# A change to a kernel

A Trainium2 kernel in raw Bass. Each change is traced through the code before it is run; then its result is given, and at the end why.

## The inputs

From the reference program:

~~~python
kernel_name = 'mk_cond_resid_d4_seqx_r4_5d671f'
~~~

The reference program's inputs, by name, type and shape:

~~~text
x: float32 [128, 64, 1024]
cond_128: float32 [128, 128]
fside_S_0: float32 [64]
L0_cond_weight: float32 [64, 16, 9]
L0_cond_c_weight: float32 [64, 128]
L1_cond_W0: float32 [128, 128]
L1_cond_b0: float32 [128]
L1_cond_W1: float32 [128, 128]
L1_cond_b1: float32 [128]
L1_cond_W2: float32 [128, 8]
L1_cond_b2: float32 [8]
L1_cond_weight: float32 [8, 64, 64, 1]
L1_cond_bias_k: float32 [8, 64]
L2_cond_W0: float32 [128, 128]
L2_cond_b0: float32 [128]
L2_cond_W1: float32 [128, 128]
L2_cond_b1: float32 [128]
L2_cond_W2: float32 [128, 8]
L2_cond_b2: float32 [8]
L2_cond_weight: float32 [8, 64, 64, 1]
L2_cond_bias_k: float32 [8, 64]
L3_cond_W0: float32 [128, 128]
L3_cond_b0: float32 [128]
L3_cond_W1: float32 [128, 128]
L3_cond_b1: float32 [128]
L3_cond_W2: float32 [128, 8]
L3_cond_b2: float32 [8]
L3_cond_weight: float32 [8, 64, 64, 1]
L3_cond_bias_k: float32 [8, 64]
~~~

## The kernel

This version passes the check below. Lines that stand in the diff are not repeated here, as marked.

~~~python
from contextlib import ExitStack
import numpy as np
import concourse.bass as bass
from concourse import mybir
F32 = mybir.dt.float32
F32R = mybir.dt.float32r
ALU = mybir.AluOpType
ACT = mybir.ActivationFunctionType
AX_X = mybir.AxisListType.X
B, C, L = 128, 64, 1024
G, CG = 4, 16
TAPS, PAD = 9, 4
# ... lines 13 to 18 stand in the diff
D = 128
K = 8
KR = K + 1
PARTS = 4
NL = 3
N = S * J
NH = C // 2
# ... lines 26 to 45 stand in the diff
        def sem(name):
            return ctx.enter_context(nc.semaphore(name))
# ... lines 48 to 70 stand in the diff
        recip = sb("recip", [B, NL])
        att = sb("att", [B, NL, K])
        att_pad = sb("att_pad", [B, NL, 128], F32R)
        att_parts = att_pad[:, :, 0:PARTS * KR].rearrange("b n (t k) -> b n t k", t=PARTS)
        att_t = sb("att_t", [128, NL, B], F32R)
        vrow = sb("vrow", [B, C])
# ... lines 77 to 89 stand in the diff
        a21_dup = sb("a21_dup", [128, 2, PR, G, 2, CG])
# ... lines 91 to 98 stand in the diff
        x_in = [sem("x_in0"), sem("x_in1")]
        stored = [sem("stored0"), sem("stored1")]
        ones_set, toep_set, zeros_set = sem("ones_set"), sem("toep_set"), sem("zeros_set")
        hid1_ps, hid1_set, hid2_ps, hid2_set = sem("hid1_ps"), sem("hid1_set"), sem("hid2_ps"), sem("hid2_set")
        c0_ps, c0_set = sem("c0_ps"), sem("c0_set")
        logit_ps, centred, exp_set, att_set = sem("logit_ps"), sem("centred"), sem("exp_set"), sem("att_set")
        softmax_chain, bias_chain = sem("softmax_chain"), sem("bias_chain")
# ... lines 106 to 126 stand in the diff
        block = ctx.enter_context(nc.Block())
        @block.sync
        def _(sp):
            def load(q, par):
                sp.dma_start(x_sb[:, par].rearrange("p g s j -> p (g s j)"),
                             x_h[bass.ds(q * 128, 128), :]).then_inc(x_in[par], 16)
            def store(q, par):
                sp.wait_ge(out_act, 2 * q + 2)
# ... lines 135 to 167 stand in the diff
            pool.wait_ge(parts_zero, 1)
            nc.gpsimd.memset(att_parts[:, :, 0::2, K:KR].bitcast(F32), 1.0).then_inc(parts_zero, 1)
# ... lines 170 to 219 stand in the diff
                              start=True, stop=True)
# ... lines 221 to 226 stand in the diff
                              a21_dup[:, par, pr].rearrange("p g r i -> p (g r i)"), a3_diag[:, par, pr, :],
                              start=True, stop=True)
# ... lines 229 to 236 stand in the diff
                v_hi, v_lo = y_hi[:, par, :, s, :], y_lo[:, par, :, s, :]
                o = mix_ps[s % 2][:, :].rearrange("p (h j) -> p h j", h=QP)
                mm(o, m_hi, v_hi, start=True, stop=False)
                mm(o, m_lo, v_hi, start=False, stop=False)
                mm(o, m_hi, v_lo, start=False, stop=True).then_inc(mix_done, 1)
            pe.wait_ge(net_in, 32)
            pe.wait_ge(ones_set, 2)
            for n in range(NL):
                last = mm(bank[4][:, B * n:B * n + B], w0[:, n, :], cond, start=True, stop=True)
            last.then_inc(hid1_ps, 1)
# ... lines 247 to 266 stand in the diff
                    pe.wait_ge(c0_set, 2)
                else:
                    pe.wait_ge(vcol_set, n)
                mm(bank[5][:, :], vcol[:], mixrow[:, n, :], start=True, stop=True).then_inc(prod_ps, 1)
            def bias_turn(n):
                pe.wait_ge(vrow_set, n + 1)
# ... lines 273 to 282 stand in the diff
            for t in range(NTAB):
                n, c = divmod(t, TG)
                if t >= len(t_bank):
                    pe.wait_ge(tab_act, t - len(t_bank) + 1)
                    pe.wait_ge(tab_dve, dve_banks(t - len(t_bank) + 1))
                for i in range(NG):
# ... lines 289 to 298 stand in the diff
                    bias_products(1)
                if t == BIAS_TURNS[1]:
                    bias_turn(1)
                if t == BIAS_PRODUCTS[1]:
                    bias_products(2)
# ... lines 304 to 309 stand in the diff
            mix(0, 0, 0)
            pe.wait_ge(vcol_set, NL)
            mix(0, 0, 1)
# ... lines 313 to 337 stand in the diff
                for pr in range(PR):
                    src = pair_ps[:, C * pr:C * pr + C].rearrange("p (g o i) -> p g o i", g=G, o=1)
                    nc.scalar.activation(a21_dup[:, par, pr], src.to_broadcast([128, G, 2, CG]),
                                         ACT.Copy).then_inc(a21_set, 1)
            def mix_high(q, par):
                act.wait_ge(mixf_set, 2 * q + 2)
                nc.scalar.activation(mix_hi[:, par].rearrange("p s n -> p (s n)"),
                                     mix_f[:].rearrange("p a r o -> p (a r o)"), ACT.Copy).then_inc(mixhi_set, 1)
            def finish(q, it, par, s):
                act.wait_ge(mix_done, 4 * q + s + 1)
                if s == 0:
                    wait(act, stored[par], 16 * it)
                nc.scalar.activation(out_sb[:, par, s, :], mix_ps[s % 2][:, :], ACT.Identity,
                                     bias=beta[:, bass.ds(S * q + s, 1)]).then_inc(out_act, 1)
            act.wait_ge(hid1_ps, 1)
# ... lines 353 to 373 stand in the diff
                for half in range(1 if shared(t) else 2):
                    src = t_bank[t % 3][C * half:C * half + C, :].rearrange("m (i p h) -> m p i h", i=NG, h=2)
                    at = NH * half + NG * c
                    for h in range(2):
                        last = nc.scalar.activation(table[n][C * h:C * h + C, :, at:at + NG],
                                                    src[:, :, :, h], ACT.Copy)
                last.then_inc(tab_act, 1)
# ... lines 381 to 426 stand in the diff
                for r in range(2):
                    nc.vector.tensor_scalar(mix_f[:, :, r, :], src, parity[:, r:r + 1], None,
                                            ALU.mult).then_inc(mixf_set, 1)
            def mix_low(q, par):
                dve.wait_ge(mixhi_set, q + 1)
                nc.vector.tensor_tensor(mix_lo[:, par].rearrange("p s n -> p (s n)"),
                                        mix_f[:].rearrange("p a r o -> p (a r o)"),
                                        mix_hi[:, par].rearrange("p s n -> p (s n)").bitcast(F32),
                                        ALU.subtract).then_inc(mixlo_set, 1)
            def finish(q, it, par, s):
                dve.wait_ge(mix_done, 4 * q + s + 1)
                if s == 1:
                    wait(dve, stored[par], 16 * it)
                nc.vector.tensor_scalar(out_sb[:, par, s, :], mix_ps[s % 2][:, :],
                                        beta[:, bass.ds(S * q + s, 1)], None, ALU.add).then_inc(out_dve, 1)
            def bias_sum(n):
                dve.wait_ge(prod_ps, n + 1)
                if n == 0:
                    dve.wait_ge(att_set, 1)
                for k in range(K):
                    if n + k:
                        dve.wait_ge(bias_chain, n * K + k)
                    ins = nc.vector.scalar_tensor_tensor(
                        out=vrow[:], in0=bank[5][:, C * k:C * k + C], scalar=att[:, n, k:k + 1], in1=vrow[:],
                        op0=ALU.mult, op1=ALU.add).then_inc(bias_chain, 1)
                dve.wait_ge(bias_chain, n * K + K)
                if n < NL - 1:
                    nc.vector.tensor_copy(top[:, 0:1], vrow[:, 0:1]).then_inc(vrow_set, 1)
# ... lines 455 to 474 stand in the diff
            dve.wait_ge(softmax_chain, 1)
            nc.vector.tensor_tensor(expo[:], logits, top[:].unsqueeze(2).to_broadcast([B, NL, K]),
                                    ALU.subtract).then_inc(centred, 1)
            dve.wait_ge(exp_set, 1)
            nc.vector.tensor_reduce(total[:], expo[:], AX_X, ALU.add).then_inc(softmax_chain, 1)
            dve.wait_ge(softmax_chain, 2)
            nc.vector.reciprocal(recip[:], total[:]).then_inc(softmax_chain, 1)
            dve.wait_ge(softmax_chain, 3)
            nc.vector.tensor_tensor(att[:], expo[:], recip[:].unsqueeze(2).to_broadcast([B, NL, K]),
                                    ALU.mult).then_inc(att_set, 1)
            dve.wait_ge(parts_zero, 2)
            dve.wait_ge(att_set, 1)
            twice = att[:].unsqueeze(2).to_broadcast([B, NL, 2, K])
            high = att_parts[:, :, 0::2, 0:K]
            nc.vector.tensor_copy(high, twice).then_inc(parts_set, 1)
# ... lines 490 to 499 stand in the diff
                src = t_bank[t % 3][C:2 * C, :].rearrange("m (i p h) -> m p i h", i=NG, h=2)
                at = NH + NG * c
                for h in range(2):
                    last = nc.vector.tensor_copy(table[n][C * h:C * h + C, :, at:at + NG], src[:, :, :, h])
                last.then_inc(tab_dve, 1)
            t_bank = [bank[4], bank[6], bank[7]]
# ... lines 506 to 561 stand in the diff
    eye = np.eye(C, dtype=f)
    def table_rows(w, m_is_out):
        w = np.concatenate([w, eye[None]])
        w = w if m_is_out else w.transpose(0, 2, 1)
        return w.reshape(KR, C, 2, NH).transpose(0, 3, 2, 1)
    def pack(parts, widths):
        parts = [np.asarray(parts[n]).reshape(-1, w) for n, w in widths.items()]
        rows = max(len(p) for p in parts)
        return np.concatenate([np.pad(p, ((0, rows - len(p)), (0, 0))) for p in parts], 1)
    ws = [a[p + "weight"].reshape(K, C, C) for p in mixes]
    net = {
        "cond": a["cond_128"].T,
        "w0": np.stack([a[p + "W0"] for p in mixes], 1),
        "w1": np.stack([a[p + "W1"] for p in mixes], 1),
        "w2": np.stack([a[p + "W2"] for p in mixes], 1),
# ... lines 577 to 589 stand in the diff
                                  biask[None]]),
        "mats": np.stack([table_rows(w, n == 0) for n, w in enumerate(ws)], 1).reshape(KR * CH, CW),
    }
    nc = bacc.Bacc("TRN2", target_bir_lowering=False, num_devices=1)
    sent, args = {}, []
    for name, v in arrays.items():
        v = np.ascontiguousarray(v)
        sent[f"in_{name}"] = v
        args.append(nc.dram_tensor(f"in_{name}", v.shape, mybir.dt.from_np(v.dtype), kind="ExternalInput").ap())
    args.append(nc.dram_tensor("out", (NQ * 128, S * QP * J), F32, kind="ExternalOutput").ap())
    cond_resid_kernel(nc, *args)
    got = run_bass_kernel_spmd(nc, [sent], core_ids=[0]).results[0]["out"]
    return got.reshape(NQ, G, 2, CG, S, QP, J).transpose(0, 4, 1, 3, 6, 5, 2).reshape(B, C, L)
~~~

## The check

Each version is built for the chip and then run in the instruction-level simulator with its race detector on. The run must end, and the outputs must be finite and agree with the reference within bounds. A version can fail by a data race, a semaphore race, a deadlock, NaN or inf, wrong values, a read of memory that it has not written, or a refusal by the build. The simulator fills memory that was never written with NaN and refuses most reads of bytes that still belong to an earlier tile.

## Change 1, to the kernel above

~~~diff
--- before.py
+++ after.py
@@ -13,6 +13,7 @@
 PH = 8
 J = L // PH
 QP = PH // 2
+JX = J + 1
 S = 4
 NQ = B // S
 PR = S // 2
@@ -26,20 +27,22 @@
 NG = 4
 TG = NH // NG
 NTAB = NL * TG
-BIAS_TURNS = (6, 14)
-BIAS_PRODUCTS = (8, 16)
+BIAS_TURNS = (5, 13)
+BIAS_PRODUCTS = (7, 15)
+CONV_AFTER = {3: (1, 0), 6: (1, 1), 9: (1, 2), 12: (1, 3), 16: (2, 0), 20: (2, 1)}
 CH = 12
 CW = NL * NH * 2 * C // CH
-NET = dict(cond=B, w0=NL * D, b01=2 * NL, cw=C, fcol=1, w1=NL * D, w2=NL * K, ident=128, parity=2)
+NET = dict(cond=B, w0=NL * D, b01=2 * NL, cw=C, fcol=1, w1=NL * D, w2=NL * K)
+KEPT = dict(ident=128, parity=2)
 ROW = dict(frow=C, b2=NL * K)
-TOEP = dict(toep=2 * G * QP * 32, eye_tap=QP * 32)
+TOEP = dict(toep=2 * G * 128, eye_tap=2 * 128)
 def columns(tile, widths):
     out, at = {}, 0
     for name, n in widths.items():
         out[name] = tile[:, at:at + n]
         at += n
     return out
-def cond_resid_kernel(nc, x_h, net_h, row_h, toep_h, mixrow_h, mats_h, out_h):
+def cond_resid_kernel(nc, x_h, net_h, kept_h, row_h, toep_h, mixrow_h, mats_h, out_h):
     with ExitStack() as ctx:
         def sb(name, shape, dt=F32):
             return ctx.enter_context(nc.sbuf_tensor(name, shape, dt))
@@ -48,23 +51,23 @@
         bank = [ctx.enter_context(nc.psum_tensor(f"bank{i}", [128, 512], F32)) for i in range(8)]
         conv_ps, mix_ps = bank[0:4], bank[4:6]
         pair_ps, comp_ps = bank[6], bank[7]
-        net = sb("net", [128, sum(NET.values())])
+        table = [sb(f"table{n}", [128, B // 2, C]) for n in range(NL)]
+        early = columns(table[2][:].rearrange("p b c -> p (b c)"), dict(net=sum(NET.values()), mixrow=NL * K * C))
+        net = early["net"]
+        mixrow = early["mixrow"][0:C + 1].rearrange("p (n m) -> p n m", n=NL)
+        kept = sb("kept", [128, sum(KEPT.values())])
         row = sb("row", [1, sum(ROW.values())])
-        toep_all = sb("toep_all", [128, sum(TOEP.values())])
         part = columns(net, NET)
-        cond, cw, ident, parity = part["cond"], part["cw"], part["ident"], part["parity"]
+        cond, cw = part["cond"], part["cw"]
+        ident, parity = columns(kept, KEPT).values()
         w0, w1, w2 = (part[n].rearrange("p (n m) -> p n m", n=NL) for n in ("w0", "w1", "w2"))
         b01 = part["b01"].rearrange("p (t n) -> p t n", t=2)
         fcol = part["fcol"][0:C, :]
         frow, b2 = columns(row, ROW).values()
-        toep, eye_tap = columns(toep_all, TOEP).values()
-        toep = toep.rearrange("p (d g h m) -> p d g h m", d=2, g=G, h=QP)
-        mixrow = sb("mixrow", [C + 1, NL, K * C])
-        mats_hi = sb("mats_hi", [KR * CH, CW], F32R)
+        toep_hi = sb("toep_hi", [128, 2, G, 128], F32R)
+        toep_lo = sb("toep_lo", [128, 2, G, 128], F32R)
         mixtab = sb("mixtab", [128, NL, NH, 2 * C], F32R)
         ones = sb("ones", [1, B])
-        hid1 = sb("hid1", [D, NL, B])
-        hid2 = sb("hid2", [D, NL, B])
         top = sb("top", [B, NL])
         expo = sb("expo", [B, NL, K])
         total = sb("total", [B, NL])
@@ -77,13 +80,20 @@
         vcol = sb("vcol", [C + 1, B])
         vdup = sb("vdup", [B, G, 2, CG])
         beta = sb("beta", [128, B])
-        table = [sb(f"table{n}", [128, B // 2, C]) for n in range(NL)]
-        x_sb = sb("x_sb", [128, 2, G, S, J])
+        x_sb = sb("x_sb", [128, 2, G, S, JX])
+        x_hi = sb("x_hi", [128, 2, G, S, JX], F32R)
+        x_lo = sb("x_lo", [128, 2, G, S, JX], F32R)
+        conv_sb = sb("conv_sb", [128, 2, G, N])
+        out_sb = sb("out_sb", [128, 2, S, QP * J])
+        y_sb, y_hi, y_lo = (mixtab[:, n].rearrange("p (r h s) j -> p r h s j", r=2, h=QP) for n in range(NL))
+        y_sb = y_sb.bitcast(F32)
         mats = x_sb[:, 1].rearrange("p g s j -> p (g s j)")[0:KR * CH, 0:CW]
-        y_hi = sb("y_hi", [128, 2, QP, S, J], F32R)
-        y_lo = sb("y_lo", [128, 2, QP, S, J], F32R)
-        out_sb = sb("out_sb", [128, 2, S, QP * J])
+        mats_hi = conv_sb[:, 1].rearrange("p g n -> p (g n)")[0:KR * CH, 0:CW].bitcast(F32R)
         mats_lo = out_sb[:, 0].rearrange("p s n -> p (s n)")[0:KR * CH, 0:CW].bitcast(F32R)
+        second = columns(out_sb[:, 1].rearrange("p s n -> p (s n)"), dict(TOEP, hid1=NL * B, hid2=NL * B))
+        toep, eye_tap = second["toep"], second["eye_tap"]
+        toep_all = out_sb[:, 1].rearrange("p s n -> p (s n)")[:, 0:sum(TOEP.values())]
+        hid1, hid2 = (second[n].rearrange("p (n b) -> p n b", n=NL) for n in ("hid1", "hid2"))
         a1_pair = sb("a1_pair", [128, 2, PR, C])
         a2_diag = sb("a2_diag", [128, 2, PR, 2 * C])
         a3_diag = sb("a3_diag", [128, 2, PR, 2 * C])
@@ -91,8 +101,8 @@
         mix_f = sb("mix_f", [128, S * G, 2, CG])
         mix_hi = sb("mix_hi", [128, 2, S, 128], F32R)
         mix_lo = sb("mix_lo", [128, 2, S, 128], F32R)
-        net_in, toep_in, mats_in, mixrow_in, tab_in = (
-            sem(n) for n in ("net_in", "toep_in", "mats_in", "mixrow_in", "tab_in"))
+        net_in, kept_in, toep_in, mats_in, mixrow_in, tab_in = (
+            sem(n) for n in ("net_in", "kept_in", "toep_in", "mats_in", "mixrow_in", "tab_in"))
         mats_hi_set, mats_lo_set, parts_zero, parts_set = (
             sem(n) for n in ("mats_hi_set", "mats_lo_set", "parts_zero", "parts_set"))
         mixtab_zero = sem("mixtab_zero")
@@ -106,21 +116,18 @@
         att_t_ps, att_t_set = sem("att_t_ps"), sem("att_t_set")
         prod_ps, vrow_set, vcol_ps, vcol_set = sem("prod_ps"), sem("vrow_set"), sem("vcol_ps"), sem("vcol_set")
         tab_ps, tab_act, tab_dve = sem("tab_ps"), sem("tab_act"), sem("tab_dve")
-        conv_done, hi_done, lo_done = sem("conv_done"), sem("hi_done"), sem("lo_done")
+        toep_hi_set, toep_lo_set = sem("toep_hi_set"), sem("toep_lo_set")
+        xhi_set, xlo_set, conv_done, conv_out = (sem(n) for n in ("xhi_set", "xlo_set", "conv_done", "conv_out"))
+        moved = [sem("moved0"), sem("moved1")]
+        yhi_set, ylo_set, a3_in = sem("yhi_set"), sem("ylo_set"), sem("a3_in")
         pair_in, a21_ps, a21_set, comp_done = sem("pair_in"), sem("a21_ps"), sem("a21_set"), sem("comp_done")
         mixf_set, mixhi_set, mixlo_set = sem("mixf_set"), sem("mixhi_set"), sem("mixlo_set")
         mix_done, out_act, out_dve = sem("mix_done"), sem("out_act"), sem("out_dve")
         def shared(t):
-            return t % 3 != 2
+            return t % 4 != 3
         def dve_banks(t):
             return sum(shared(u) for u in range(t))
         PEEL = 4
-        def steps(eng, step, first=0, last=NQ):
-            for q in range(first, PEEL):
-                step(q, q // 2, q % 2)
-            with eng.Fori(PEEL // 2, last // 2) as it:
-                for par in range(2):
-                    step(2 * it + par, it, par)
         def wait(eng, s, value):
             if not isinstance(value, int) or value > 0:
                 eng.wait_ge(s, value)
@@ -135,33 +142,57 @@
                 sp.wait_ge(out_dve, 2 * q + 2)
                 sp.dma_start(out_h[bass.ds(q * 128, 128), :],
                              out_sb[:, par].rearrange("p s n -> p (s n)")).then_inc(stored[par], 16)
-            sp.dma_start(net[:], net_h).then_inc(net_in, 16)
+            def move(q, par, g):
+                if g == 0:
+                    wait(sp, ylo_set, q - 1)
+                sp.wait_ge(conv_out, 4 * q + g + 1)
+                sp.dma_start(y_sb[32 * g:32 * g + 32, par].rearrange("p h s j -> p h (s j)"),
+                             conv_sb[:, par, g, :]).then_inc(moved[par], 16)
+            sp.dma_start(net, net_h).then_inc(net_in, 16)
+            sp.dma_start(kept[:], kept_h).then_inc(kept_in, 16)
             sp.dma_start(row[:], row_h).then_inc(net_in, 16)
-            sp.dma_start(toep_all[:], toep_h).then_inc(toep_in, 16)
+            sp.dma_start(toep_all, toep_h).then_inc(toep_in, 16)
+            sp.dma_start(mats, mats_h).then_inc(mats_in, 16)
             load(0, 0)
-            sp.dma_start(mats, mats_h).then_inc(mats_in, 16)
-            sp.dma_start(mixrow[:], mixrow_h).then_inc(mixrow_in, 16)
+            sp.dma_start(mixrow, mixrow_h).then_inc(mixrow_in, 16)
             sp.wait_ge(mixtab_zero, 2)
-            sp.wait_ge(zeros_set, 4)
-            for i, (src, ready) in enumerate(((mats_hi[:], mats_hi_set), (mats_lo, mats_lo_set))):
+            for i, (src, ready) in enumerate(((mats_hi, mats_hi_set), (mats_lo, mats_lo_set))):
                 sp.wait_ge(ready, 1)
                 for j in range(2):
                     rows = slice(KR * (2 * i + j), KR * (2 * i + j + 1))
                     dst = mixtab[rows].rearrange("k n c m -> k (n c m)").rearrange("k (c n) -> k c n", c=CH)
                     sp.dma_start(dst.bitcast(F32), src.bitcast(F32)).then_inc(tab_in, 16)
             load(1, 1)
-            def step(q, it, par):
-                sp.wait_ge(conv_done, 4 * q + 4)
-                load(q + 2, par)
-                if not isinstance(q, int) or q > 0:
-                    store(q - 1, 1 - par)
-            steps(sp, step, 0, NQ - 2)
+            sp.wait_ge(xhi_set, 1)
+            sp.wait_ge(xlo_set, 1)
+            load(2, 0)
+            sp.wait_ge(tab_ps, TG)
+            for g in range(G):
+                move(0, 0, g)
+            def step(q, par):
+                if not isinstance(q, int) or q + 2 < NQ:
+                    sp.wait_ge(xhi_set, q + 1)
+                    sp.wait_ge(xlo_set, q + 1)
+                    load(q + 2, par)
+                move(q, par, 0)
+                if not isinstance(q, int) or q >= 3:
+                    store(q - 3, 1 - par)
+                for g in range(1, G):
+                    move(q, par, g)
+            for q in range(1, PEEL):
+                step(q, q % 2)
+            with sp.Fori(PEEL // 2, NQ // 2 - 1) as it:
+                step(2 * it, 0)
+                step(2 * it + 1, 1)
+            step(NQ - 2, 0)
+            step(NQ - 1, 1)
             for q in range(NQ - 3, NQ):
                 store(q, q % 2)
             for par in range(2):
                 sp.wait_ge(stored[par], 16 * (NQ // 2))
         @block.gpsimd
         def _(pool):
+            nc.gpsimd.memset(mixtab[:, 1:].bitcast(F32), 0.0).then_inc(mixtab_zero, 1)
             nc.gpsimd.memset(ones[:], 1.0).then_inc(ones_set, 1)
             nc.gpsimd.memset(vcol[:], 1.0).then_inc(ones_set, 1)
             nc.gpsimd.memset(att_pad[:].bitcast(F32), 0.0).then_inc(parts_zero, 1)
@@ -170,50 +201,59 @@
             nc.gpsimd.memset(a2_diag[:], 0.0).then_inc(zeros_set, 1)
             nc.gpsimd.memset(a3_diag[:], 0.0).then_inc(zeros_set, 1)
             pool.wait_ge(zeros_set, 2)
-            nc.gpsimd.memset(mixtab[C // 2:C, 1:].bitcast(F32), 0.0).then_inc(zeros_set, 1)
-            pool.wait_ge(zeros_set, 3)
-            nc.gpsimd.memset(mixtab[C:, 1:].bitcast(F32), 0.0).then_inc(zeros_set, 1)
-            pool.wait_ge(zeros_set, 4)
-            pool.wait_ge(tab_act, NTAB)
-            pool.wait_ge(tab_dve, dve_banks(NTAB))
-            def step(q, it, par):
+            def lower_mats(q, par):
                 wait(pool, a21_ps, q - 1)
+                wait(pool, a3_in, 2 * q if not isinstance(q, int) or q > 1 else 0)
+                here = bass.ds(PR * q, PR)
+                wait(pool, pair_in, 3 * q)
+                nc.gpsimd.tensor_copy(a1_pair[:, par], table[0][:, here, :]).then_inc(pair_in, 1)
+                for h in range(2):
+                    rows = slice(C * h, C * h + C)
+                    pool.wait_ge(pair_in, 3 * q + h + 1)
+                    nc.gpsimd.tensor_copy(a2_diag[rows, par, :, C * h:C * h + C],
+                                          table[1][rows, here, :]).then_inc(pair_in, 1)
+            def upper_mats(q, par):
                 wait(pool, comp_done, q - 1)
+                pool.wait_ge(pair_in, 3 * q + 3)
                 here = bass.ds(PR * q, PR)
-                wait(pool, pair_in, 5 * q)
-                n = 0
-                nc.gpsimd.tensor_copy(a1_pair[:, par], table[0][:, here, :]).then_inc(pair_in, 1)
-                for t, diag in ((table[1], a2_diag), (table[2], a3_diag)):
-                    for h in range(2):
-                        rows = slice(C * h, C * h + C)
-                        pool.wait_ge(pair_in, 5 * q + n + 1)
-                        n += 1
-                        nc.gpsimd.tensor_copy(diag[rows, par, :, C * h:C * h + C],
-                                              t[rows, here, :]).then_inc(pair_in, 1)
-            steps(pool, step)
+                for h in range(2):
+                    rows = slice(C * h, C * h + C)
+                    wait(pool, a3_in, 2 * q + h)
+                    nc.gpsimd.tensor_copy(a3_diag[rows, par, :, C * h:C * h + C],
+                                          table[2][rows, here, :]).then_inc(a3_in, 1)
+            def tables_full(t):
+                pool.wait_ge(tab_act, t)
+                pool.wait_ge(tab_dve, dve_banks(t))
+            tables_full(2 * TG)
+            lower_mats(0, 0)
+            lower_mats(1, 1)
+            pool.wait_ge(pair_in, 6)
+            tables_full(NTAB)
+            upper_mats(0, 0)
+            upper_mats(1, 1)
+            def step(q, par):
+                lower_mats(q, par)
+                upper_mats(q, par)
+            for q in range(2, PEEL):
+                step(q, q % 2)
+            with pool.Fori(PEEL // 2, NQ // 2) as it:
+                step(2 * it, 0)
+                step(2 * it + 1, 1)
         @block.tensor
         def _(pe):
             mm = nc.tensor.matmul
-            def conv_own(q, it, par, qp):
-                if qp == 0:
-                    pe.wait_ge(x_in[par], 16 * it + 16)
-                wait(pe, hi_done, 4 * q + qp - 3)
-                wait(pe, lo_done, 4 * q + qp - 3)
-                for g in range(G):
-                    mm(conv_ps[qp][32 * g:32 * g + 32, :], toep[:, 0, g, qp, :],
-                       x_sb[:, par, g].rearrange("p s j -> p (s j)"), start=True, stop=False)
-            def conv_next(par, qp):
-                o = conv_ps[qp][:, :].rearrange("p (s j) -> p s j", s=S)
-                src, dst = (slice(0, J - 1), slice(1, J)) if qp < QP // 2 else (slice(1, J), slice(0, J - 1))
-                for g in range(G):
-                    last = mm(o[32 * g:32 * g + 32, :, dst], toep[:, 1, g, qp, :], x_sb[:, par, g, :, src],
-                              start=False, stop=True)
+            def conv(q, par, g):
+                if g == 0:
+                    pe.wait_ge(xhi_set, q + 1)
+                    pe.wait_ge(xlo_set, q + 1)
+                wait(pe, conv_out, 4 * q + g - 3)
+                o = conv_ps[g][:, :].rearrange("p (s j) -> p s j", s=S)
+                for i, (w, v) in enumerate(((toep_hi, x_hi), (toep_lo, x_hi), (toep_hi, x_lo))):
+                    for d in range(2):
+                        last = mm(o, w[:, d, g, :], v[:, par, g, :, d:d + J], start=i + d == 0, stop=i + d == 3)
                 last.then_inc(conv_done, 1)
-            def conv(q, it, par, qp):
-                conv_own(q, it, par, qp)
-                conv_next(par, qp)
             def compose_lower(q, par):
-                pe.wait_ge(pair_in, 5 * q + 5)
+                pe.wait_ge(pair_in, 3 * q + 3)
                 wait(pe, a21_set, 2 * q)
                 for pr in range(PR):
                     last = mm(pair_ps[:, C * pr:C * pr + C], a2_diag[:, par, pr, :], a1_pair[:, par, pr, :],
@@ -221,6 +261,7 @@
                 last.then_inc(a21_ps, 1)
             def compose_upper(q, par):
                 pe.wait_ge(a21_set, 2 * q + 2)
+                pe.wait_ge(a3_in, 2 * q + 2)
                 wait(pe, mixf_set, 2 * q)
                 for pr in range(PR):
                     last = mm(comp_ps[:, 128 * pr:128 * pr + 128],
@@ -229,8 +270,8 @@
                 last.then_inc(comp_done, 1)
             def mix(q, par, s):
                 if s == 0:
-                    pe.wait_ge(hi_done, 4 * q + 4)
-                    pe.wait_ge(lo_done, 4 * q + 4)
+                    pe.wait_ge(yhi_set, q + 1)
+                    pe.wait_ge(ylo_set, q + 1)
                     pe.wait_ge(mixlo_set, q + 1)
                 wait(pe, out_dve if s % 2 else out_act, 2 * q + s // 2)
                 m_hi, m_lo = mix_hi[:, par, s, :], mix_lo[:, par, s, :]
@@ -247,20 +288,20 @@
             mm(bank[5][:, 0:C], cond, cw, start=True, stop=False)
             mm(bank[5][:, 0:C], ones[:], frow, start=False, stop=True).then_inc(c0_ps, 1)
             mm(bank[6][0:C, 0:B], cw, cond, start=True, stop=True).then_inc(c0_ps, 1)
-            pe.wait_ge(toep_set, 1)
-            conv(0, 0, 0, 0)
             pe.wait_ge(hid1_set, NL)
             for n in range(NL):
                 last = mm(bank[7][:, B * n:B * n + B], w1[:, n, :], hid1[:, n, :], start=True, stop=True)
             last.then_inc(hid2_ps, 1)
-            conv(0, 0, 0, 1)
             pe.wait_ge(hid2_set, NL)
             for n in range(NL):
                 o = bank[4][:, K * n:K * n + K]
                 mm(o, hid2[:, n, :], w2[:, n, :], start=True, stop=False)
                 last = mm(o, ones[:], b2[:, K * n:K * n + K], start=False, stop=True)
             last.then_inc(logit_ps, 1)
-            conv(0, 0, 0, 2)
+            pe.wait_ge(toep_hi_set, 1)
+            pe.wait_ge(toep_lo_set, 1)
+            conv(0, 0, 0)
+            conv(0, 0, 1)
             def bias_products(n):
                 if n == 0:
                     pe.wait_ge(mixrow_in, 16)
@@ -273,10 +314,12 @@
                 nc.tensor.transpose(bank[5][0:C, 0:B], vrow[:], ident).then_inc(vcol_ps, 1)
             bias_products(0)
             pe.wait_ge(parts_set, 2)
+            pe.wait_ge(kept_in, 16)
             for n in range(NL):
                 last = nc.tensor.transpose(bank[7][:, B * n:B * n + B], att_pad[:, n, :].bitcast(F32), ident)
             last.then_inc(att_t_ps, 1)
-            conv(0, 0, 0, 3)
+            conv(0, 0, 2)
+            conv(0, 0, 3)
             pe.wait_ge(att_t_set, 1)
             pe.wait_ge(tab_in, 16 * PARTS)
             t_bank = [bank[4], bank[6], bank[7]]
@@ -289,10 +332,9 @@
                     last = mm(t_bank[t % 3][:, B * i:B * i + B], mixtab[:, n, NG * c + i, :], att_t[:, n, :],
                               start=True, stop=True)
                 last.then_inc(tab_ps, 1)
-                if t % 6 == 2:
-                    conv_own(1, 0, 1, t // 6)
-                if t % 6 == 5:
-                    conv_next(1, t // 6)
+                if t in CONV_AFTER:
+                    q, g = CONV_AFTER[t]
+                    conv(q, q % 2, g)
                 if t == BIAS_TURNS[0]:
                     bias_turn(0)
                 if t == BIAS_PRODUCTS[0]:
@@ -304,6 +346,8 @@
             pe.wait_ge(vrow_set, NL)
             nc.tensor.transpose(bank[5][:, 0:B], vdup[:].rearrange("b g r o -> b (g r o)"),
                                 ident).then_inc(vcol_ps, 1)
+            conv(2, 0, 2)
+            conv(2, 0, 3)
             compose_lower(0, 0)
             compose_upper(0, 0)
             compose_lower(1, 1)
@@ -313,25 +357,38 @@
             compose_upper(1, 1)
             mix(0, 0, 2)
             mix(0, 0, 3)
-            def step(q, it, par):
-                for qp in range(QP):
-                    conv(q, it, par, qp)
-                    if qp == 0:
-                        compose_lower(q, par)
-                    if qp == 2:
-                        compose_upper(q, par)
-                    mix(q - 1, 1 - par, qp)
-            steps(pe, step, 2)
+            def step(q, par):
+                for g in range(G):
+                    conv(q, par, g)
+                    if g == 0:
+                        compose_lower(q - 1, 1 - par)
+                    if g == 2:
+                        compose_upper(q - 1, 1 - par)
+                    mix(q - 2, par, g)
+            step(3, 1)
+            with pe.Fori(PEEL // 2, NQ // 2) as it:
+                step(2 * it, 0)
+                step(2 * it + 1, 1)
+            compose_lower(NQ - 1, 1)
+            for s in range(S // 2):
+                mix(NQ - 2, 0, s)
+            compose_upper(NQ - 1, 1)
+            for s in range(S // 2, S):
+                mix(NQ - 2, 0, s)
             for s in range(S):
                 mix(NQ - 1, 1, s)
         @block.scalar
         def _(act):
-            def y_high(q, par, qp):
-                act.wait_ge(conv_done, 4 * q + qp + 1)
-                if qp == 0:
-                    wait(act, mix_done, 4 * q - 4)
-                nc.scalar.activation(y_hi[:, par, qp], conv_ps[qp][:, :].rearrange("p (s j) -> p s j", s=S),
-                                     ACT.Copy).then_inc(hi_done, 1)
+            def x_high(q, it, par):
+                act.wait_ge(x_in[par], 16 * it + 16)
+                wait(act, conv_done, 4 * q - 4)
+                nc.scalar.activation(x_hi[:, par].rearrange("p g s j -> p (g s j)"),
+                                     x_sb[:, par].rearrange("p g s j -> p (g s j)"), ACT.Copy).then_inc(xhi_set, 1)
+            def conv_copy(q, it, par, g):
+                act.wait_ge(conv_done, 4 * q + g + 1)
+                if g == 0:
+                    wait(act, moved[par], 16 * G * it)
+                nc.scalar.activation(conv_sb[:, par, g, :], conv_ps[g][:, :], ACT.Copy).then_inc(conv_out, 1)
             def a21_copy(q, par):
                 act.wait_ge(a21_ps, q + 1)
                 wait(act, comp_done, q - 1)
@@ -353,21 +410,26 @@
             for n in range(NL):
                 nc.scalar.activation(hid1[:, n, :], bank[4][:, B * n:B * n + B], ACT.Gelu,
                                      bias=b01[:, 0, n:n + 1]).then_inc(hid1_set, 1)
+            act.wait_ge(toep_set, 1)
+            nc.scalar.activation(toep_hi[:].rearrange("p d g m -> p (d g m)"), toep,
+                                 ACT.Copy).then_inc(toep_hi_set, 1)
             act.wait_ge(hid2_ps, 1)
             for n in range(NL):
                 nc.scalar.activation(hid2[:, n, :], bank[7][:, B * n:B * n + B], ACT.Gelu,
                                      bias=b01[:, 1, n:n + 1]).then_inc(hid2_set, 1)
-            y_high(0, 0, 0)
             act.wait_ge(mats_in, 16)
-            nc.scalar.activation(mats_hi[:], mats, ACT.Copy).then_inc(mats_hi_set, 1)
+            nc.scalar.activation(mats_hi, mats, ACT.Copy).then_inc(mats_hi_set, 1)
+            x_high(0, 0, 0)
             act.wait_ge(centred, 1)
             nc.scalar.activation(expo[:], expo[:], ACT.Exp).then_inc(exp_set, 1)
-            y_high(0, 0, 1)
-            y_high(0, 0, 2)
+            conv_copy(0, 0, 0, 0)
+            conv_copy(0, 0, 0, 1)
             act.wait_ge(att_t_ps, 1)
             nc.scalar.activation(att_t[:], bank[7][:, 0:NL * B].rearrange("k (n b) -> k n b", n=NL),
                                  ACT.Copy).then_inc(att_t_set, 1)
-            y_high(0, 0, 3)
+            conv_copy(0, 0, 0, 2)
+            conv_copy(0, 0, 0, 3)
+            x_high(1, 0, 1)
             def table_bank(t):
                 n, c = divmod(t, TG)
                 act.wait_ge(tab_ps, t + 1)
@@ -381,46 +443,65 @@
             t_bank = [bank[4], bank[6], bank[7]]
             for t in range(NTAB):
                 table_bank(t)
-                if t % 6 == 0 and t:
-                    y_high(1, 1, t // 6 - 1)
+                if t - 1 in CONV_AFTER:
+                    q, g = CONV_AFTER[t - 1]
+                    conv_copy(q, q // 2, q % 2, g)
+                if t == TG:
+                    x_high(2, 1, 0)
                 if t - 1 in BIAS_TURNS:
                     act.wait_ge(vcol_ps, BIAS_TURNS.index(t - 1) + 1)
                     nc.scalar.activation(vcol[0:C, :], bank[5][0:C, 0:B], ACT.Copy).then_inc(vcol_set, 1)
-            y_high(1, 1, 3)
             a21_copy(0, 0)
+            conv_copy(2, 1, 0, 2)
+            conv_copy(2, 1, 0, 3)
             act.wait_ge(vcol_ps, NL)
             nc.scalar.activation(beta[:], bank[5][:, 0:B], ACT.Copy).then_inc(vcol_set, 1)
+            x_high(3, 1, 1)
             mix_high(0, 0)
             a21_copy(1, 1)
             act.wait_ge(vcol_set, NL)
             finish(0, 0, 0, 0)
             mix_high(1, 1)
             finish(0, 0, 0, 2)
-            def step(q, it, par, itm):
-                y_high(q, par, 0)
-                a21_copy(q, par)
-                finish(q - 1, itm, 1 - par, 0)
-                y_high(q, par, 1)
-                y_high(q, par, 2)
-                mix_high(q, par)
-                finish(q - 1, itm, 1 - par, 2)
-                y_high(q, par, 3)
-            for q in range(2, PEEL):
-                step(q, q // 2, q % 2, (q - 1) // 2)
-            with act.Fori(PEEL // 2, NQ // 2) as it:
-                step(2 * it, it, 0, it - 1)
-                step(2 * it + 1, it, 1, it)
+            def step(q, it, par, it_next):
+                conv_copy(q, it, par, 0)
+                if not isinstance(q, int) or q + 1 < NQ:
+                    x_high(q + 1, it_next, 1 - par)
+                a21_copy(q - 1, 1 - par)
+                finish(q - 2, it - 1, par, 0)
+                conv_copy(q, it, par, 1)
+                conv_copy(q, it, par, 2)
+                mix_high(q - 1, 1 - par)
+                finish(q - 2, it - 1, par, 2)
+                conv_copy(q, it, par, 3)
+            step(3, 1, 1, 2)
+            with act.Fori(PEEL // 2, NQ // 2 - 1) as it:
+                step(2 * it, it, 0, it)
+                step(2 * it + 1, it, 1, it + 1)
+            step(NQ - 2, NQ // 2 - 1, 0, NQ // 2 - 1)
+            step(NQ - 1, NQ // 2 - 1, 1, NQ // 2)
+            a21_copy(NQ - 1, 1)
+            finish(NQ - 2, NQ // 2 - 1, 0, 0)
+            mix_high(NQ - 1, 1)
+            finish(NQ - 2, NQ // 2 - 1, 0, 2)
             finish(NQ - 1, NQ // 2 - 1, 1, 0)
             finish(NQ - 1, NQ // 2 - 1, 1, 2)
         @block.vector
         def _(dve):
-            def y_low(q, par, qp):
-                dve.wait_ge(hi_done, 4 * q + qp + 1)
-                if qp == 0:
-                    wait(dve, mix_done, 4 * q - 4)
-                nc.vector.tensor_tensor(y_lo[:, par, qp].rearrange("p s j -> p (s j)"), conv_ps[qp][:, :],
-                                        y_hi[:, par, qp].rearrange("p s j -> p (s j)").bitcast(F32),
-                                        ALU.subtract).then_inc(lo_done, 1)
+            def x_low(q, par):
+                dve.wait_ge(xhi_set, q + 1)
+                wait(dve, conv_done, 4 * q - 4)
+                nc.vector.tensor_tensor(x_lo[:, par].rearrange("p g s j -> p (g s j)"),
+                                        x_sb[:, par].rearrange("p g s j -> p (g s j)"),
+                                        x_hi[:, par].rearrange("p g s j -> p (g s j)").bitcast(F32),
+                                        ALU.subtract).then_inc(xlo_set, 1)
+            def y_split(q, it, par):
+                dve.wait_ge(moved[par], 16 * G * it + 16 * G)
+                wait(dve, mix_done, 4 * q - 4)
+                v, hi, lo = (t[:, par].rearrange("p h s j -> p (h s j)") for t in (y_sb, y_hi, y_lo))
+                nc.vector.tensor_copy(hi, v).then_inc(yhi_set, 1)
+                dve.wait_ge(yhi_set, q + 1)
+                nc.vector.tensor_tensor(lo, v, hi.bitcast(F32), ALU.subtract).then_inc(ylo_set, 1)
             def mix_full(q):
                 dve.wait_ge(comp_done, q + 1)
                 src = comp_ps[:, 0:S * C].rearrange("p (a o) -> p a o", o=CG)
@@ -455,20 +536,23 @@
                 else:
                     src = vrow[:].rearrange("b (g o i) -> b g o i", g=G, o=1)
                     nc.vector.tensor_copy(vdup[:], src.to_broadcast([B, G, 2, CG])).then_inc(vrow_set, 1)
-            nc.vector.memset(mixtab[C // 2:C, 0].bitcast(F32), 0.0).then_inc(mixtab_zero, 1)
-            nc.vector.memset(mixtab[C:, 0].bitcast(F32), 0.0).then_inc(mixtab_zero, 1)
+            nc.vector.memset(mixtab[:, 0].bitcast(F32), 0.0).then_inc(mixtab_zero, 1)
             dve.wait_ge(toep_in, 16)
-            own = toep[:, 0].rearrange("p g h m -> p g (h m)")
-            nc.vector.tensor_tensor(own, own, eye_tap.unsqueeze(1).to_broadcast([128, G, QP * 32]),
-                                    ALU.add).then_inc(toep_set, 1)
+            taps = toep.rearrange("p (d g m) -> p d g m", d=2, g=G)
+            eyes = eye_tap.rearrange("p (d o m) -> p d o m", d=2, o=1)
+            nc.vector.tensor_tensor(taps, taps, eyes.to_broadcast([128, 2, G, 128]), ALU.add).then_inc(toep_set, 1)
             dve.wait_ge(c0_ps, 2)
             nc.vector.tensor_copy(vrow[:], bank[5][:, 0:C]).then_inc(c0_set, 1)
             dve.wait_ge(ones_set, 2)
             nc.vector.tensor_scalar(vcol[0:C, :], bank[6][0:C, 0:B], fcol, None, ALU.add).then_inc(c0_set, 1)
-            y_low(0, 0, 0)
+            dve.wait_ge(toep_hi_set, 1)
+            nc.vector.tensor_tensor(toep_lo[:].rearrange("p d g m -> p (d g m)"), toep,
+                                    toep_hi[:].rearrange("p d g m -> p (d g m)").bitcast(F32),
+                                    ALU.subtract).then_inc(toep_lo_set, 1)
             dve.wait_ge(mats_hi_set, 1)
-            nc.vector.tensor_tensor(mats_lo, mats, mats_hi[:].bitcast(F32),
+            nc.vector.tensor_tensor(mats_lo, mats, mats_hi.bitcast(F32),
                                     ALU.subtract).then_inc(mats_lo_set, 1)
+            x_low(0, 0)
             logits = bank[4][:, 0:NL * K].rearrange("b (n k) -> b n k", n=NL)
             dve.wait_ge(logit_ps, 1)
             nc.vector.tensor_reduce(top[:], logits, AX_X, ALU.max).then_inc(softmax_chain, 1)
@@ -490,10 +574,8 @@
             dve.wait_ge(parts_set, 1)
             nc.vector.tensor_tensor(att_parts[:, :, 1::2, 0:K], twice, high.bitcast(F32),
                                     ALU.subtract).then_inc(parts_set, 1)
-            y_low(0, 0, 1)
-            y_low(0, 0, 2)
             bias_sum(0)
-            y_low(0, 0, 3)
+            x_low(1, 1)
             def table_bank(t):
                 n, c = divmod(t, TG)
                 dve.wait_ge(tab_ps, t + 1)
@@ -506,56 +588,64 @@
             for t in range(NTAB):
                 if shared(t):
                     table_bank(t)
-                if t % 6 == 0 and t:
-                    y_low(1, 1, t // 6 - 1)
+                if t == TG + 1:
+                    x_low(2, 0)
                 if t - 1 in BIAS_PRODUCTS:
                     bias_sum(BIAS_PRODUCTS.index(t - 1) + 1)
-            y_low(1, 1, 3)
+            y_split(0, 0, 0)
+            x_low(3, 1)
             mix_full(0)
             mix_low(0, 0)
             dve.wait_ge(vcol_set, NL)
             finish(0, 0, 0, 1)
+            y_split(1, 0, 1)
             mix_full(1)
             mix_low(1, 1)
             finish(0, 0, 0, 3)
-            def step(q, it, par, itm):
-                y_low(q, par, 0)
-                y_low(q, par, 1)
-                finish(q - 1, itm, 1 - par, 1)
-                mix_full(q)
-                y_low(q, par, 2)
-                mix_low(q, par)
-                y_low(q, par, 3)
-                finish(q - 1, itm, 1 - par, 3)
-            for q in range(2, PEEL):
-                step(q, q // 2, q % 2, (q - 1) // 2)
-            with dve.Fori(PEEL // 2, NQ // 2) as it:
+            def step(q, it, par, it_prev):
+                if not isinstance(q, int) or q + 1 < NQ:
+                    x_low(q + 1, 1 - par)
+                finish(q - 2, it - 1, par, 1)
+                y_split(q - 1, it_prev, 1 - par)
+                mix_full(q - 1)
+                mix_low(q - 1, 1 - par)
+                finish(q - 2, it - 1, par, 3)
+            step(3, 1, 1, 1)
+            with dve.Fori(PEEL // 2, NQ // 2 - 1) as it:
                 step(2 * it, it, 0, it - 1)
                 step(2 * it + 1, it, 1, it)
+            step(NQ - 2, NQ // 2 - 1, 0, NQ // 2 - 2)
+            step(NQ - 1, NQ // 2 - 1, 1, NQ // 2 - 1)
+            y_split(NQ - 1, NQ // 2 - 1, 1)
+            mix_full(NQ - 1)
+            mix_low(NQ - 1, 1)
+            finish(NQ - 2, NQ // 2 - 1, 0, 1)
+            finish(NQ - 2, NQ // 2 - 1, 0, 3)
             finish(NQ - 1, NQ // 2 - 1, 1, 1)
             finish(NQ - 1, NQ // 2 - 1, 1, 3)
 def toeplitz(weight):
     w = weight.reshape(G, CG, CG, TAPS)
-    out = np.zeros((CG, PH, 2, G, QP, 2, CG), weight.dtype)
+    out = np.zeros((CG, PH, 2, G, 2, CG, QP), weight.dtype)
     for p in range(PH):
         for n in range(PH):
-            for side in range(2):
-                shift = 0 if side == 0 else (-PH if n < PH // 2 else PH)
-                tap = p + shift - n + PAD
+            for d in range(2):
+                tap = p + PH * d - n
                 if 0 <= tap < TAPS:
-                    out[:, p, side, :, n // 2, n % 2, :] = w[:, :, :, tap].transpose(2, 0, 1)
-    return out.reshape(128, 2, G, QP, 2 * CG)
+                    out[:, p, d, :, n % 2, :, n // 2] = w[:, :, :, tap].transpose(2, 0, 1)
+    return out.reshape(128, 2, G, 128)
 def kernel(**inputs):
     import concourse.bacc as bacc
     from concourse.bass_utils import run_bass_kernel_spmd
     a = {k: np.asarray(v) for k, v in inputs.items()}
     f = np.float32
     mixes = [f"L{n}_cond_" for n in (1, 2, 3)]
-    x = a["x"].reshape(NQ, S, G, CG, J, PH).transpose(0, 3, 5, 2, 1, 4).reshape(NQ * 128, G * N)
-    eye_tap = np.zeros((CG, PH, QP, 2, CG), f)
+    x = np.pad(a["x"], ((0, 0), (0, 0), (PAD, PH - PAD)))
+    x = x.reshape(NQ, S, G, CG, JX, PH).transpose(0, 3, 5, 2, 1, 4).reshape(NQ * 128, G * S * JX)
+    eye_tap = np.zeros((CG, PH, 2, 2, CG, QP), f)
     for c in range(CG):
-        for p in range(PH):
-            eye_tap[c, p, p // 2, p % 2, c] = 1
+        for n in range(PH):
+            d, p = divmod(n + PAD, PH)
+            eye_tap[c, p, d, n % 2, c, n // 2] = 1
     parity = np.zeros((G, 2, CG, 2), f)
     parity[:, 0, :, 0] = 1
     parity[:, 1, :, 1] = 1
@@ -577,13 +667,12 @@
         "b01": np.stack([np.stack([a[p + b] for p in mixes], 1) for b in ("b0", "b1")], 1),
         "cw": a["L0_cond_c_weight"].T,
         "fcol": a["fside_S_0"],
-        "ident": np.eye(128, dtype=f),
-        "parity": parity,
     }
     biask = np.stack([a[p + "bias_k"].reshape(K * C) for p in mixes])
     arrays = {
         "x": x,
         "net": pack(net, NET),
+        "kept": pack({"ident": np.eye(128, dtype=f), "parity": parity}, KEPT),
         "row": pack({"frow": a["fside_S_0"], "b2": np.concatenate([a[p + "b2"] for p in mixes])}, ROW),
         "toep": pack({"toep": toeplitz(a["L0_cond_weight"]), "eye_tap": eye_tap}, TOEP),
         "mixrow": np.concatenate([np.stack([w.transpose(2, 0, 1).reshape(C, K * C) for w in ws], 1),
~~~

### Trace

1. Hunks in order.
 - Constants: `JX = 129`, earlier bias turns, `CONV_AFTER`, `KEPT` split from `NET`, `TOEP` of 1024+256 columns.
 - Buffers: `net` and `mixrow` move into `table[2]`; `mats_hi` into `conv_sb[:, 1]`; toep, hid1 and hid2 into `out_sb[:, 1]`; `y_sb`, `y_hi`, `y_lo` into `mixtab[:, 0..2]`. New: `x_hi`, `x_lo`, `toep_hi`, `toep_lo`, `conv_sb`, `kept`.
 - Semaphores: `kept_in`, `toep_hi_set`, `toep_lo_set`, `xhi_set`, `xlo_set`, `conv_out`, `moved`, `yhi_set`, `ylo_set`, `a3_in`. `shared(t)` becomes `t % 4 != 3`.
 - SP: `move` DMAs, new order. Pool: full-width memset, `lower_mats`/`upper_mats`, `tables_full`.
 - PE, ACT, DVE: convolution per group in split precision, everything one tile later. Host: padded x, new Toeplitz layout.

2. Space, bytes per partition. table 49152, mixtab 49152, three x buffers 49536, conv_sb 16384, out_sb 16384, toep_hi/lo 8192: 188800. a1, a2, a3, a21: 7168. mix_f, mix_hi, mix_lo: 10240. att_pad, att_t: 3072. kept 520, row 352, ones 512, vrow 256, vcol, vdup, beta 1536: 212456. Small softmax tiles 228: 212684. The Trainium skill gives about 208 KiB usable, which is 212992. It fits narrowly, and rounding the few small tiles to 32 bytes adds under 100 bytes.

3. Values. Padded x index is l + tap, so `tap = p + PH * d - n` with J+1 blocks is right; the identity tap sits at n+4, as `divmod(n + PAD, PH)` gives. Output partitions are (r, i, h), 64r+4i+h. `move` sends [128, 512] into [32, 4, 512], so partition 32g+16r+i gets h in order, which the mixing layout needs. The destination steps partitions in dim 0 only. Start is at i+d=0 and stop at 3, each met once among the six matmuls.

4. Does `net`/`mixrow` outlive its bytes? TG=8, so table[2] is first written for t=16 after `tab_ps` reaches 17. `bias_products(2)` runs on PE after t=15 and before t=16, and matmuls complete in program order. 2527 columns fit in 4096. Closed.

5. `y_sb` lies on mixtab[:, 0], read by t=0..7; `sp.wait_ge(tab_ps, TG)` precedes the moves. `y_lo` half 0 is read by t=16..19, and DVE has waited for `tab_ps` 23 at its last shared table, t=22. Half 1 is read by t=20..23; `y_split(1, 0, 1)` follows `finish(0, 0, 0, 1)`, whose `mix_done` comes after them. All ordered.

6. `mats_hi` in conv_sb[:, 1]: PE waits `tab_in` 64 before any conv of q=1, so `conv_copy(1, ...)` cannot precede those DMA reads. `mats` in x_sb[:, 1] is reloaded only after both `ready` waits. toep and hid in out_sb[:, 1] total 1280+768=2048, read before PE could raise `mix_done` to 5.

7. x ring: `x_high(q)` waits `conv_done` 4q-4, the end of conv(q-2); load(q+2) waits both `xhi_set` and `xlo_set` at q+1. For q=2 that is `conv_done` 4; for q=29 load 31 is the last. conv(q, g) waits `conv_out` 4q+g-3, the copy of the same bank one tile back.

8. `moved[par]`: four DMAs give 64 per tile. The next tile of that parity needs `ylo_set` q-1, after y_split(q-2), so full multiples are never filled by a later tile. `kept_in` is waited for on PE only; DVE's parity read follows `tab_ps`, raised after that wait.

9. Progress. ACT reaches `x_high(1)` after conv_copy(0,3); DVE reaches `x_low(1)` after `bias_sum(0)`, which needs only products(0). PE at t=3 then has `xlo_set` 2. At t=16 conv(2,0) needs `x_high(2)` (ACT t=8) and `x_low(2)` (DVE t=9). SP's load(2,0) needs only the first splits. Stores lag by three, with `finish` lagging by two. No cycle appears.

10. The pool's old gate, `pool.wait_ge(tab_act, NTAB)` and `pool.wait_ge(tab_dve, dve_banks(NTAB))`, is gone from in front of `pair_in`. Now `tables_full(2 * TG)` precedes `lower_mats(0, 0)`, so `pair_in` can reach 3 once tables 0..15 are copied. Did the old gate protect anything besides the tables? `pair_ps` is bank[6], and `t_bank = [bank[4], bank[6], bank[7]]`: t=22 has 22 % 3 = 1, also bank[6].

11. Readers of bank[6] for t=22: ACT in `table_bank(22)`, and DVE too, since 22 % 4 = 2 makes it shared. Writer: `compose_lower(0, 0)`, into columns 0..127 of bank[6]. Its waits are `pe.wait_ge(pair_in, 3 * q + 3)`, i.e. 3, and `a21_set` at 0, which is skipped.

12. Do earlier PE waits cover it? At t=23, `tab_act` 21 and `tab_dve` of `dve_banks(21)`: tables 0..20 only. `vrow_set` 3 comes from DVE's bias_sum(2) at t=16. `conv(2, 0, 2)` and `conv(2, 0, 3)` wait `conv_out` 7 and 8, ACT's copies after t=10 and t=13. No wait implies table 22 was copied. Twelve conv matmuls delay PE, but delay is not an order. The write and the reads of bank[6] are unordered, and the skill makes two engines in one bank and quadrant a collision.

13. Bank 7 by comparison: compose_upper(0) waits `a21_set` 2, which ACT raises after table 23, and `a3_in` 2, behind `tables_full(NTAB)`. Bank 4 is protected by `mixlo_set`. Only the first `compose_lower` is exposed.

14. Weighing: values, space, aliases and progress hold on the printed lines. The missing order between copying t=22 out of bank[6] and `compose_lower(0, 0)` overwriting it exists whatever the timing, so the race detector is expected to report a PSUM data race there.

Verdict before the run: it fails with a data race (chance of passing: 13 in 100).

### Result

The version failed with a data race.

~~~text
PsumBankConflict: PSUM bank conflict (core 0): DVE READ(bank6) and the earlier PE WRITE(bank6) both use PSUM bank 6, partitions 64-95, and nothing orders them: the earlier instruction is PE instruction #193 and engine DVE is only synchronized with PE instructions through #175.
Prior Instruction I-688 :  PE Matmult wait:S[pair_in]>=3 out=[dt.float32@bank6_set:[[512, 128], [1, 64]]] in=[dt.float32@a1_pair_set:[[256, 128], [1, 64]], dt.float32@a2_diag_set:[[512, 128], [1, 128]]] start_tensor_calc=True stop_tensor_calc=True tile_size=(128, 128) tile_position=(0, 0) 
Current Instruction I-1525 : DVE TensorCopy wait:S[tab_ps]>=23 out=[dt.float32@table2_set+56:[[4096, 64], [64, 64], [1, 4]]] in=[dt.float32@bank6_set+32768:[[512, 64], [2, 64], [128, 4]]] 
~~~

## Trying a fix

Steps 10 to 12 found it. PE's Matmult I-688, behind only `pair_in` >= 3, is `compose_lower(0, 0)`; DVE's TensorCopy I-1525, at `tab_ps` >= 23, is table 22's copy from bank6. PE must wait for both engines' table copies, leaving Pool's early start.

~~~diff
--- before.py
+++ after.py
@@ -349,4 +349,6 @@
             conv(2, 0, 2)
             conv(2, 0, 3)
+            pe.wait_ge(tab_act, NTAB)
+            pe.wait_ge(tab_dve, dve_banks(NTAB))
             compose_lower(0, 0)
             compose_upper(0, 0)
~~~

Both readers of table 22 raise their counts after leaving bank6, so the first pair matmul now follows them. The counts are totals, so no later increment is left uncounted. ACT and DVE finish their tables with nothing from `compose_lower`, and the conv matmuls still come first, so no cycle forms. The remaining risk is a second fault in the deeper x, y and store rings or the loop tails, which the early stop may have hidden. Chance of passing: 77 in 100.

The patched version passed the check.

The pass confirms that the two waits order `compose_lower(0, 0)` after both engines' copies of table 22, and the check found no second fault behind it; the patched version was not run on a chip. It is a cure and keeps Pool's early `lower_mats`. `NTAB` also waits for ACT's copy of table 23, which lies in bank 7, so the first composition can no longer overlap that copy. A count of `NTAB - 1` for `tab_act` would already cover table 22.

## Why change 1 failed

The rule is that two engines touching one PSUM bank and quadrant need an order between them; the message applies it, and the Trainium skill's PSUM page states it. Before the change Pool waited for all table copies ahead of its first `pair_in` increment, and so held PE back too. A chip could be harmed: an overlap raises `PSUM_COLLISION`, and an early write replaces table values still to be read. Whether a chip's timing would bring the two together was not tried.

The trace in hindsight. The forecast was right, by the real cause; steps 10 to 12 decided it. The message shows the DVE half of the pair. The ACT reads of table 22, named in step 11, were equally unordered, and the `tab_act` wait of the patched version closes them.

The pass of the patched version settles, for the simulator, the doubts over space, aliases, values and progress in steps 2 to 9. Step 13's claim that only the first `compose_lower` was exposed fits a repair placed just before it.

To carry over. When a wait on one engine is loosened so that work starts earlier, list every PSUM bank that the wait also guarded through a later semaphore, and check that the next writer of each bank is still ordered after all the bank's readers, by a wait of its own or through a chain of other waits.
